# A change to a kernel

A Trainium2 kernel in Tile for eight cores. Each change is traced through the code before it is run; then its result is given, and at the end why.

## The inputs

From the reference program:

~~~python
kernel_name = 'mk_seq_postln_d2_jaxref_r8_9d0209'
~~~

The reference program's inputs, by name, type and shape, before any split over the cores:

~~~text
L0_attn_input: bfloat16 [8, 512, 128]
L0_attn_qkv: bfloat16 [128, 3, 16, 64]
L0_attn_q_bias: bfloat16 [16, 64]
L0_attn_positional: bfloat16 [32, 16, 64]
L0_attn_out_kernel: bfloat16 [1024, 128]
L0_attn_out_bias: bfloat16 [128]
L0_ffn_Wg: bfloat16 [128, 8]
L0_ffn_bg: bfloat16 [8]
L0_ffn_W1: bfloat16 [8, 128, 256]
L0_ffn_b1: bfloat16 [8, 256]
L0_ffn_W2: bfloat16 [8, 256, 128]
L0_ffn_b2: bfloat16 [8, 128]
L1_attn_wq: bfloat16 [128, 128]
L1_attn_bq: bfloat16 [128]
L1_attn_wk: bfloat16 [128, 128]
L1_attn_bk: bfloat16 [128]
L1_attn_wv: bfloat16 [128, 128]
L1_attn_bv: bfloat16 [128]
L1_attn_wo: bfloat16 [128, 128]
L1_attn_bo: bfloat16 [128]
L1_attn_wfq: bfloat16 [128, 128]
L1_attn_bfq: bfloat16 [128]
L1_attn_wfg: bfloat16 [128, 128]
L1_attn_bfg: bfloat16 [128]
L1_attn_up: bfloat16 [16, 1, 8]
L1_attn_uz: bfloat16 [16, 1, 8]
L1_ffn_gate_w: bfloat16 [128, 8]
L1_ffn_w1: bfloat16 [8, 128, 512]
L1_ffn_w2: bfloat16 [8, 512, 128]
~~~

## The kernel

This version passes the check below. Parts that the changes do not touch are left out, as marked.

~~~python
import ml_dtypes
import numpy as np
from concourse import bass, mybir
F32 = mybir.dt.float32
BF = mybir.dt.bfloat16
AF = mybir.ActivationFunctionType
ALU = mybir.AluOpType
AX = mybir.AxisListType
S_W = (3.0 * 128 * 16 * 64) ** (-0.25)
S_O = S_W * (1024 * 128) ** (-0.25)
EPS = 1e-5
CORES = ("core_a", "core_b", "hbm")
def input_shard_spec():
    return {"L0_attn_input": (CORES, None, None)}
def _const_tables():
    s, f = 512, 16
    i = np.arange(f, dtype=np.float64)
    w = 1250.0 ** (-(2 * i) / 32.0)
    t = np.arange(s, dtype=np.float64)
    ang = w[:, None] * t[None, :]
    sn, cs = np.sin(ang), np.cos(ang)
    amp = np.sqrt(2.0) * 32.0 ** (-0.5) / S_W
# ... lines 23 to 30 left out
    u2l = u2 - u2h
    one = np.ones_like(u)
    kc = np.zeros((128, s))
    for g in range(4):
        for r, row in enumerate([-2 * u2h, 4 * u, -2 * one, -2 * u2h, 4 * u, -2 * one, -2 * u2l]):
            kc[32 * g + 8 + r] = row
    ident = np.eye(128)
    tri = np.triu(np.ones((128, 128)))
    m16 = np.zeros((128, 16))
    for n in range(16):
        m16[n * 8:(n + 1) * 8, n] = 1.0
    sel = np.zeros((128, 8, 128))
    for e in range(8):
        sel[e, e, :] = 1.0
    sel = sel.reshape(128, 1024)
    parts = [("ident", ident), ("tqe", tqe), ("tqo", tqo), ("tri", tri), ("m16", m16), ("kc", kc), ("sel", sel)]
    off, cols, o = {}, [], 0
    for name, a in parts:
        off[name] = (o, a.shape[1])
        cols.append(a)
        o += a.shape[1]
    return np.concatenate(cols, 1).astype(ml_dtypes.bfloat16), off, kt.astype(ml_dtypes.bfloat16)
def kernel(tc, ins, outs, stage=None):
    nc = tc.nc
    out = outs[0]
    V, A, G, T, SP = nc.vector, nc.scalar, nc.gpsimd, nc.tensor, nc.sync
    MAN = {mybir.EngineType.PE, mybir.EngineType.Activation, mybir.EngineType.DVE}
    tab, off, kt_np = _const_tables()
    tab_d = nc.inline_tensor(tab, name="tabs")
    kt_d = nc.inline_tensor(kt_np, name="ktab")
    id32_d = nc.inline_tensor(np.eye(128, dtype=np.float32), name="id32")
    big = np.full((128, 896), -1e30)
    big[:, 0:384] = 0.0
    big[:, 384:512] = np.triu(big[:, 512:640], 1)
    neg_d = nc.inline_tensor(big.astype(ml_dtypes.bfloat16), name="neg")
    zero_d = nc.inline_tensor(np.zeros((128, 512), ml_dtypes.bfloat16), name="zeros")
    lt_d = nc.inline_tensor(np.array([[1.0 if r < c else 0.0 for r in range(8)] for c in range(8)], np.float32), name="lt")
    cst = tc.sbuf_pool(name="cst", bufs=1)
    with cst as C, tc.sbuf_pool(name="wk", bufs=2) as W, tc.psum_pool(name="ps", bufs=2) as PS:
        made = {}
        def ct(shape, dt, name):
            if name not in made:
                made[name] = C.tile(shape, dt, name=name, tag=name)
            return made[name]
        def misc(shape, dt=F32):
            return PS.tile(shape, dt, name="m", tag="m", bufs=4)
        A.preload_act_table_set("natural_log_exp_and_others")
        pid = SP.partition_id()
        x_sb = ct([128, 4, 128], BF, "x_sb")
        tabs = ct([128, tab.shape[1]], BF, "tabs_sb")
        wq = ct([128, 1024], BF, "wq")
        wk = ct([128, 1024], BF, "wk")
        wv = ct([128, 1024], BF, "wv")
        prow = ct([32, 1024], BF, "prow")
        vrow = ct([8, 128], BF, "vrow")
        vrow5 = ct([5, 128], BF, "vrow5")
        id32 = ct([128, 128], F32, "id32_sb")
        kk = ct([128, 16, 512], BF, "kk")
        kkz = ct([128, 16, 512], BF, "kkz")
        kk4 = kk[:].rearrange("x (p two) k -> x p two k", two=2)
        qkv = ins["L0_attn_qkv"][:, :, :, :].rearrange("x a n h -> x a (n h)")
        A.dma_start(out=wq[:, 0:512], in_=qkv[:, 0, 0:512])
        SP.dma_start(out=tabs[:, 0:128], in_=tab_d[:, 0:128])
        SP.dma_start(out=prow[:], in_=ins["L0_attn_positional"][:, :, :].rearrange("f n h -> f (n h)"))
        SP.dma_start(out=x_sb[:], in_=ins["L0_attn_input"][0, :, :].rearrange("(i p) d -> p i d", p=128))
        G.dma_start(out=vrow[0:8, :], in_=ins["L0_attn_q_bias"][:, :].rearrange("(p two) h -> p (two h)", two=2))
        A.dma_start(out=wk[:], in_=qkv[:, 1, :])
        SP.dma_start(out=tabs[:, 128:1152], in_=tab_d[:, 128:1152])
        def kt_fill(p0, p1, eng):
            for two in range(2):
                lo = 64 * (1 - two)
                eng.dma_start(out=kk4[lo:lo + 64, p0:p1, two, :], in_=kt_d[:, :].unsqueeze(1).to_broadcast([64, p1 - p0, 512]))
        kt_fill(0, 1, SP)
        SP.dma_start(out=wq[:, 512:1024], in_=qkv[:, 0, 512:1024])
        SP.dma_start(out=wv[:], in_=qkv[:, 2, :])
        kt_fill(1, 3, SP)
        kt_fill(3, 8, SP)
        for k, nm in enumerate(("bq", "bk", "bv")):
            G.dma_start(out=vrow5[k:k + 1, :], in_=ins["L1_attn_" + nm][:].unsqueeze(0))
        for k, nm in enumerate(("up", "uz")):
            G.dma_start(out=vrow5[3 + k:4 + k, :], in_=ins["L1_attn_" + nm][:, :, :].rearrange("n o d -> o (n d)"))
        SP.dma_start(out=tabs[:, 1152:], in_=tab_d[:, 1152:])
        SP.dma_start(out=id32[:], in_=id32_d[:, :])
        wo0 = ct([128, 8, 128], BF, "wo0")
        SP.dma_start(out=wo0[:], in_=ins["L0_attn_out_kernel"][:, :].rearrange("(c p) d -> p c d", p=128))
        row0 = ct([1, 128], BF, "row0")
        SP.dma_start(out=row0[:], in_=ins["L0_attn_out_bias"][:].unsqueeze(0))
        wgb = ct([128, 8], BF, "wgb")
        SP.dma_start(out=wgb[:], in_=ins["L0_ffn_Wg"][:, :])
        bgb = ct([1, 8], BF, "bgb")
        SP.dma_start(out=bgb[:], in_=ins["L0_ffn_bg"][:].unsqueeze(0))
        b1 = ct([128, 256], BF, "b1")
        b2 = ct([128, 128], BF, "b2")
        G.memset(b1[:], 0.0)
        G.memset(b2[:], 0.0)
        SP.dma_start(out=b1[0:8, :], in_=ins["L0_ffn_b1"][:, :])
        w1s = {}
        for nm in ("wq", "wk", "wv", "wo", "wfq", "wfg"):
            w1s[nm] = ct([128, 128], BF, "l1" + nm)
            SP.dma_start(out=w1s[nm][:], in_=ins["L1_attn_" + nm][:, :])
        r1 = {}
        for nm in ("bo", "bfq", "bfg"):
            r1[nm] = ct([1, 128], BF, "l1r" + nm)
            SP.dma_start(out=r1[nm][:], in_=ins["L1_attn_" + nm][:].unsqueeze(0))
        bpad = ct([1, 2, 4, 4, 32], BF, "bpad")
        G.memset(bpad[:], 0.0)
        SP.dma_start(out=bpad[:, 0, :, :, 0:8], in_=ins["L1_attn_bq"][:].unsqueeze(0).rearrange("o (a g d) -> o a g d", a=4, g=4))
        SP.dma_start(out=bpad[:, 1, :, :, 0:8], in_=ins["L1_attn_bk"][:].unsqueeze(0).rearrange("o (a g d) -> o a g d", a=4, g=4))
        wqp = ct([128, 4, 4, 32], BF, "wqp")
        wkp = ct([128, 4, 4, 32], BF, "wkp")
        cf = ct([128, 4, 4, 4, 32], BF, "cf")
        SP.dma_start(out=wqp[:].rearrange("x a g r -> x (a g r)"), in_=zero_d[:, :])
        SP.dma_start(out=wkp[:].rearrange("x a g r -> x (a g r)"), in_=zero_d[:, :])
        SP.dma_start(out=cf[:].rearrange("x i a g r -> x i (a g r)"), in_=zero_d[:, :].unsqueeze(1).to_broadcast([128, 4, 512]))
        SP.dma_start(out=b2[0:8, :], in_=ins["L0_ffn_b2"][:, :])
        w1 = ct([128, 8, 256], BF, "w1")
        SP.dma_start(out=w1[:], in_=ins["L0_ffn_W1"][:, :, :].rearrange("e d f -> d e f"))
        w2 = ct([128, 8, 2, 128], BF, "w2")
        SP.dma_start(out=w2[:], in_=ins["L0_ffn_W2"][:, :, :].rearrange("e (f u) d -> f e u d", u=2))
        gwb = ct([128, 8], BF, "gwb")
        SP.dma_start(out=gwb[:], in_=ins["L1_ffn_gate_w"][:, :])
        f1 = ct([128, 8, 512], BF, "f1")
        f2 = ct([128, 8, 4, 128], BF, "f2")
        ltr = ct([1, 8], F32, "ltr")
        SP.dma_start(out=ltr[:], in_=lt_d[bass.ds(pid, 1), :])
        def late_loads(after):
            for dst in (kkz[0:1, 0, 0:1], f1[0:1, 0, 0:1], f2[0:1, 0, 0, 0:1]):
                G.tensor_copy(dst, after)
            SP.dma_start(out=kkz[:], in_=zero_d[:, :].unsqueeze(1).to_broadcast([128, 16, 512]))
            SP.dma_start(out=f1[:], in_=ins["L1_ffn_w1"][:, :, :].rearrange("e d f -> d e f"))
            SP.dma_start(out=f2[:], in_=ins["L1_ffn_w2"][:, :, :].rearrange("e (f u) d -> f e u d", u=4))
        def tb(name, rows=128):
            o, n = off[name]
            return tabs[0:rows, o:o + n]
        ident, tri = tb("ident"), tb("tri")
        sel = tb("sel").rearrange("x (e c) -> x e c", e=8)
        tqs = (tb("tqe"), tb("tqo"))
        ppbd = ct([128, 8, 128], BF, "ppbd")
        V.memset(ppbd[:], 0.0)
        onesb = ct([128, 256], BF, "onesb")
        V.memset(onesb[:], 1.0)
        ones32 = ct([1, 128], F32, "ones32")
        V.memset(ones32[:], 1.0)
        epsc = ct([128, 1], F32, "epsc")
        V.memset(epsc[:], EPS)
        vx = [ct([128, 16, 65], BF, f"vx{j}") for j in range(4)]
        v1a = ct([128, 4, 16, 9], BF, "v1a")
        v1 = [v1a[:, j, :, :] for j in range(4)]
        for j in range(4):
            G.memset(vx[j][:, :, 64:65], 1.0)
            G.memset(v1[j][:, :, 8:9], 1.0)
        wqr = ct([128, 8, 4, 64], BF, "wqr")
        wq3 = wq[:].rearrange("x (p two h) -> x p two h", two=2, h=64)
        wqT = ct([128, 8, 128], BF, "wqTt")
        vcol = ct([128, 13], F32, "vcol")
        vcb = ct([128, 8], BF, "vcb0")
        bqr = ct([128, 8, 2], F32, "bqr")
        xT = ct([128, 512], BF, "xT")
        def wq_transposes(hf):
            ps = misc([128, 4, 128], BF)
            for p in range(4):
                T.transpose(ps[:, p, :], wq[:, (4 * hf + p) * 128:(4 * hf + p + 1) * 128], ident)
            V.tensor_copy(wqT[:, 4 * hf:4 * hf + 4, :], ps[:])
        def wq_copies(hf):
            A.activation(wqr[:, 4 * hf:4 * hf + 4, 0, :], wq3[:, 4 * hf:4 * hf + 4, 0, :], AF.Copy)
            A.activation(wqr[:, 4 * hf:4 * hf + 4, 3, :], wq3[:, 4 * hf:4 * hf + 4, 1, :], AF.Copy)
        def wq_fold(p0, p1):
            ps = misc([128, p1 - p0, 128])
            for p in range(p0, p1):
                T.matmul(ps[:, p - p0, :], lhsT=wqT[:, p, :], rhs=ppbd[:, p, :], start=True, stop=True)
            V.tensor_copy(wqr[:, p0:p1, 1:3, :].rearrange("x p a h -> x p (a h)"), ps[:])
        def start():
            wq_transposes(0)
            wq_copies(0)
            ps = misc([128, 8, 64])
            for p in range(8):
                T.matmul(ps[:, p, :], lhsT=prow[:, p * 128:(p + 1) * 128],
                         rhs=tabs[0:32, 0:32].unsqueeze(1).to_broadcast([32, 2, 32]), start=True, stop=True)
            A.activation(ppbd[64:128, :, 64:128], ps[64:128, :, :], AF.Copy)
            V.tensor_copy(ppbd[0:64, :, 0:64], ps[0:64, :, :])
            ps = misc([128, 512], BF)
            for i in range(4):
                T.transpose(ps[:, i * 128:(i + 1) * 128], x_sb[:, i, :], ident)
            A.activation(xT[:], ps[:], AF.Copy)
            wq_fold(0, 2)
            ps = misc([128, 8], BF)
            T.transpose(ps[:], vrow[0:8, :], tabs[0:8, 0:8])
            V.tensor_copy(vcb[:], ps[:])
            ps = misc([128, 8])
            for p in range(8):
                T.matmul(ps[64:128, p:p + 1], lhsT=ppbd[:, p, 0:64], rhs=vcb[:, p:p + 1], start=True, stop=True)
                T.matmul(ps[0:64, p:p + 1], lhsT=ppbd[:, p, 64:128], rhs=vcb[:, p:p + 1], start=True, stop=True)
            V.tensor_scalar(bqr[64:128, :, 0], ps[64:128, :], 1.0 / S_W, None, ALU.mult)
            V.tensor_scalar(bqr[0:64, :, 1], ps[0:64, :], 1.0 / S_W, None, ALU.mult)
            V.tensor_scalar(bqr[0:64, :, 0], vcb[0:64, :], 1.0 / S_W, None, ALU.mult)
            V.tensor_scalar(bqr[64:128, :, 1], vcb[64:128, :], 1.0 / S_W, None, ALU.mult)
        qr = ct([128, 16, 512], BF, "qr")
        osb = ct([128, 4, 16, 64], BF, "osb")
        rls = ct([128, 2, 4, 16], F32, "rls")
        rl, rl1 = rls[:, 0, :, :], rls[:, 1, :, :]
        def vproj(half, j):
            ps = misc([128, 512])
            T.matmul(ps[:], lhsT=xT[:, j * 128:(j + 1) * 128], rhs=wv[:, half * 512:(half + 1) * 512], start=True, stop=True)
            A.activation(vx[j][:, half * 8:half * 8 + 8, 0:64], ps[:].rearrange("t (n h) -> t n h", h=64), AF.Copy)
        def qproj(n):
            p, two = n // 2, n % 2
            ps = misc([128, 512])
            T.matmul(ps[:], lhsT=wqr[:, p, 2 * two:2 * two + 2, :].rearrange("x a h -> x (a h)"), rhs=xT[:], start=True, stop=True)
            V.scalar_tensor_tensor(qr[:, n, :], ps[:], bqr[:, p, two:two + 1], tqs[two], ALU.add, ALU.mult)
        def kproj(p):
            ps = misc([128, 512])
            T.matmul(ps[:], lhsT=wk[:, p * 128:(p + 1) * 128], rhs=xT[:], start=True, stop=True)
            if p == 0:
                A.activation(kk[0:64, 0, :], ps[0:64, :], AF.Copy)
                V.tensor_copy(kk[64:128, 1, :], ps[64:128, :])
            else:
                ks = W.tile([128, 512], BF, name="ks", tag="ks", bufs=2)
                A.activation(ks[:], ps[:], AF.Copy)
                G.tensor_copy(kk[0:64, 2 * p, :], ks[0:64, :])
                G.tensor_copy(kk[64:128, 2 * p + 1, :], ks[64:128, :])
        def score(dst, n, j, q0, q1):
            T.matmul(dst, lhsT=kk[:, n, j * 128:(j + 1) * 128], rhs=qr[:, n, q0:q1], start=True, stop=True)
        def causal(ap_list, pattern):
            G.affine_select(ap_list, ap_list, pattern=pattern, compare_op=ALU.is_ge, fill=0.0, base=0, channel_multiplier=-1)
        SC = S_W / 8.0
        units = [(0, n) for n in range(16)] + [(2, n) for n in range(16)] + [(3, n) for n in range(16)]
        def s0(u, P0):
            i, n = u
            s = P0.tile([128, 512], F32, name="S0", tag="S0", bufs=2)
            if i == 0:
                score(s[:, 0:256], n, 0, 0, 256)
                score(s[:, 256:384], n, 1, 128, 256)
            else:
                for j in range(i + 1):
                    score(s[:, j * 128:(j + 1) * 128], n, j, i * 128, (i + 1) * 128)
            return s
        def exp0(u, s):
            i, n = u
            w = 512 if i == 3 else 384
            pt = W.tile([128, 512], BF, name=("pta", "", "ptb", "ptc")[i], tag="pt", bufs=6)
            A.activation(pt[:, 0:w], s[:, 0:w], AF.Exp, scale=SC)
            if i == 0:
                causal(pt[:, 0:384].rearrange("k (c b) -> k c b", b=128)[:, 0:3:2, :], [[0, 2], [1, 128]])
            else:
                causal(pt[:, i * 128:(i + 1) * 128], [[1, 128]])
            return pt
        def pv0(u, pt, st, P0):
            i, n = u
            if i == 0:
                if n % 2 == 0:
                    st["o"] = P0.tile([128, 2, 2, 65], F32, name="o0", tag="o0", bufs=2)
                o, a = st["o"], n % 2
                T.matmul(o[:, 0, a, :], lhsT=pt[:, 0:128], rhs=vx[0][:, n, :], start=True, stop=True)
                T.matmul(o[:, 1, a, :], lhsT=pt[:, 128:256], rhs=vx[0][:, n, :], start=True, stop=False)
                T.matmul(o[:, 1, a, :], lhsT=pt[:, 256:384], rhs=vx[1][:, n, :], start=False, stop=True)
                if a == 1:
                    V.reciprocal(rl[:, 0:2, n - 1:n + 1], o[:, :, :, 64])
                    V.tensor_tensor(osb[:, 0:2, n - 1:n + 1, :], o[:, :, :, 0:64],
                                    rl[:, 0:2, n - 1:n + 1].unsqueeze(3).to_broadcast([128, 2, 2, 64]), ALU.mult)
            else:
                if n % 4 == 0:
                    st["o"] = P0.tile([128, 4, 65], F32, name="o0", tag="o0", bufs=2)
                o = st["o"]
                for j in range(i + 1):
                    T.matmul(o[:, n % 4, :], lhsT=pt[:, j * 128:(j + 1) * 128], rhs=vx[j][:, n, :], start=j == 0, stop=j == i)
                if n % 4 == 3:
                    V.reciprocal(rl[:, i, n - 3:n + 1], o[:, :, 64])
                    V.tensor_tensor(osb[:, i, n - 3:n + 1, :], o[:, :, 0:64],
                                    rl[:, i, n - 3:n + 1].unsqueeze(2).to_broadcast([128, 4, 64]), ALU.mult)
        bg = []
        def advance():
            for g in list(bg):
                if next(g, "end") == "end":
                    bg.remove(g)
        def unsafe(rs, shape):
            b0 = ct(shape, F32, "x2o_2")
            b1_ = ct(shape, F32, "x2o_3")
            bad = ct([128, 1], F32, "uns2")
            badb = ct([128, 1], BF, "uns3")
            V.tensor_scalar(b0[:], rs, 1e-25, None, ALU.is_lt)
            V.scalar_tensor_tensor(b1_[:], rs, 1e20, b0[:], ALU.is_gt, ALU.add, accum_out=bad[:])
            V.tensor_copy(badb[:], bad[:])
            return badb
        def rows(s, scale, vs, d, dst):
            mx = W.tile([128, 1], F32, name="mx", tag="mx", bufs=2)
            V.tensor_reduce(mx[:], s, AX.X, ALU.max)
            V.tensor_scalar(mx[:], mx[:], -scale, None, ALU.mult)
            pr = W.tile([128, 512], BF, name="pr", tag="pt", bufs=6)
            A.activation(pr[:], s, AF.Exp, scale=scale, bias=mx[:])
            ps = misc([128, 4, 128], BF)
            for j in range(4):
                T.transpose(ps[:, j, :], pr[:, j * 128:(j + 1) * 128], ident)
            pt = W.tile([128, 4, 128], BF, name="prT", tag="pt", bufs=6)
            V.tensor_copy(pt[:], ps[:])
            o = misc([128, d + 1])
            for j in range(4):
                T.matmul(o[:], lhsT=pt[:, j, :], rhs=vs(j), start=j == 0, stop=j == 3)
            lr = W.tile([128, 1], F32, name="lr", tag="lr", bufs=2)
            V.reciprocal(lr[:], o[:, d:d + 1])
            V.tensor_scalar(dst, o[:, 0:d], lr[:], None, ALU.mult)
        K = {}
        def prep():
            xb = ct([128, 4, 128], F32, "xb")
            ps = misc([128, 128])
            T.matmul(ps[:], lhsT=onesb[0:1, 0:128], rhs=row0[:], start=True, stop=True)
            V.tensor_tensor(xb[:], x_sb[:], ps[:].unsqueeze(1).to_broadcast([128, 4, 128]), ALU.add)
            yield
            bgB = ct([128, 8], F32, "bgB")
            ps = misc([128, 8])
            T.matmul(ps[:], lhsT=onesb[0:1, 0:128], rhs=bgb[:], start=True, stop=True)
            V.tensor_copy(bgB[:], ps[:])
            b1T = ct([128, 2, 8], F32, "b1T")
            ps = misc([128, 2, 8], BF)
            for u in range(2):
                T.transpose(ps[:, u, :], b1[0:8, bass.ds(u, 128, step=2)], tabs[0:8, 0:8])
            V.tensor_copy(b1T[:], ps[:])
            ps = misc([128, 5], BF)
            T.transpose(ps[:], vrow5[:], tabs[0:5, 0:5])
            V.tensor_copy(vcol[:, 8:13], ps[:])
            yield
            lqT = ct([128, 128], BF, "lqT")
            ps = misc([128, 128], BF)
            T.transpose(ps[:], w1s["wq"][:], ident)
            V.tensor_copy(lqT[:], ps[:])
            yield
            wc = ct([128, 128], BF, "wc")
            wgl = ct([128, 128], F32, "wgl")
            ps = misc([128, 2, 128])
            T.matmul(ps[:, 0, :], lhsT=lqT[:], rhs=w1s["wfq"][:], start=True, stop=True)
            T.matmul(ps[:, 1, :], lhsT=lqT[:], rhs=w1s["wfg"][:], start=True, stop=True)
            V.tensor_copy(wc[:], ps[:, 0, :])
            V.tensor_scalar(wgl[:], ps[:, 1, :], 1.0 / 512, None, ALU.mult)
            vb = ct([128, 5], BF, "vb")
            G.tensor_copy(vb[:], vcol[:, 8:13])
            yield
            bc_row = ct([1, 128], F32, "bc_row")
            bvo = ct([128, 128], BF, "bvo")
            G.memset(bvo[:], 0.0)
            one1 = onesb[0:1, 0:1]
            ps = misc([1, 2, 128])
            T.matmul(ps[:, 0, :], lhsT=vb[:, 0:1], rhs=w1s["wfq"][:], start=True, stop=False)
            T.matmul(ps[:, 0, :], lhsT=vb[:, 0:1], rhs=w1s["wfg"][:], start=False, stop=False)
            T.matmul(ps[:, 0, :], lhsT=one1, rhs=r1["bfq"][:], start=False, stop=False)
            T.matmul(ps[:, 0, :], lhsT=one1, rhs=r1["bfg"][:], start=False, stop=True)
            T.matmul(ps[:, 1, :], lhsT=vb[:, 2:3], rhs=w1s["wo"][:], start=True, stop=False)
            T.matmul(ps[:, 1, :], lhsT=one1, rhs=r1["bo"][:], start=False, stop=True)
            V.tensor_copy(bc_row[:], ps[:, 0, :])
            V.tensor_copy(bvo[0:1, :], ps[:, 1, :])
            yield
            upz = ct([128, 2, 16], BF, "upz")
            up1 = ct([128, 2, 16], BF, "up1")
            for k in range(2):
                V.tensor_scalar(upz[:, k, :], tb("m16"), vcol[:, 11 + k:12 + k], -2.0, ALU.mult, ALU.mult)
                V.tensor_scalar(up1[:, k, :], tb("m16"), vcol[:, 11 + k:12 + k], None, ALU.mult)
            yield
            bqk = ct([128, 8], F32, "bqk")
            ps = misc([128, 8])
            for k in range(2):
                for a in range(4):
                    T.matmul(ps[:, 4 * k + a:4 * k + a + 1], lhsT=bpad[:, k, a, :, :].rearrange("o g r -> o (g r)"), rhs=one1, start=True, stop=True)
            V.tensor_scalar(bqk[:, 0:4], ps[:, 0:4], 8.0 ** -0.5, None, ALU.mult)
            V.tensor_copy(bqk[:, 4:8], ps[:, 4:8])
            yield
            G.tensor_scalar(wqp[:, :, :, 0:8], w1s["wq"][:].rearrange("x (a g d) -> x a g d", a=4, g=4), 8.0 ** -0.5, None, ALU.mult)
            G.tensor_copy(wkp[:, :, :, 0:8], w1s["wk"][:].rearrange("x (a g d) -> x a g d", a=4, g=4))
            kcb = ct([128, 4, 512], BF, "kcb")
            for a in range(4):
                V.tensor_scalar(kcb[:, a, :], tb("kc"), bqk[:, 4 + a:5 + a], None, ALU.add)
                yield
            K.update(kcb=kcb, bgB=bgB, wqp=wqp, wkp=wkp, cf=cf, xb=xb, b1T=b1T, wc=wc, wgl=wgl,
                     bc_row=bc_row, bvo=bvo, upz=upz, up1=up1, bqk=bqk)
        def stats(pre, mv):
            st = W.tile([128, 6], F32, name="st", tag="st", bufs=4)
            V.bn_stats(st[:], pre)
            V.bn_aggr(mv, st[:])
        def rstd(rs, var):
            A.activation(rs, var, AF.Ln, bias=epsc[:])
            A.activation(rs, rs, AF.Exp, scale=-0.5)
        x1 = ct([128, 4, 128], F32, "x1")
        x2 = ct([128, 4, 128], F32, "x2")
        x2b = ct([128, 4, 128], BF, "x2b")
        x3 = ct([128, 4, 128], F32, "x3")
        x2T = ct([128, 512], BF, "x2T")
        xs = ct([128, 3], F32, "xs")
        kk1 = ct([128, 4, 512], BF, "kk1")
        def post0(tl, act, pad=True):
            nt, N, c0, tag = len(tl), 128 * len(tl), 128 * tl[0], f"_{tl[0]}"
            mv = ct([128, nt, 2], F32, "mv" + tag)
            rs = ct([128, nt], F32, "rs" + tag)
            for k, i in enumerate(tl):
                ot = W.tile([128, 8, 128], BF, name="ot", tag="ot", bufs=2)
                ps = misc([128, 8, 128], BF)
                for c in range(8):
                    T.transpose(ps[:, c, :], osb[:, i, 2 * c:2 * c + 2, :].rearrange("t n h -> t (n h)"), ident)
                yield
                if act(k):
                    A.activation(ot[:], ps[:], AF.Copy)
                else:
                    V.tensor_copy(ot[:], ps[:])
                yield
                ps = misc([128, 128])
                for c in range(8):
                    T.matmul(ps[:], lhsT=ot[:, c, :], rhs=wo0[:, c, :], start=c == 0, stop=c == 7)
                yield
                V.scalar_tensor_tensor(x1[:, i, :], ps[:], S_O, K["xb"][:, i, :], ALU.mult, ALU.add)
                stats(x1[:, i, :], mv[:, k, :])
            yield
            rstd(rs[:], mv[:, :, 1])
            yield
            for k, i in enumerate(tl):
                V.tensor_scalar(x1[:, i, :], x1[:, i, :], mv[:, k, 0:1], rs[:, k:k + 1], ALU.subtract, ALU.mult)
            yield
            xt16 = ct([128, N], BF, "xt16" + tag)
            xtl = ct([128, N], BF, "xtl" + tag)
            ps = misc([128, N])
            for k, i in enumerate(tl):
                T.transpose(ps[:, k * 128:(k + 1) * 128], x1[:, i, :], id32[:])
            yield
            A.activation(xt16[:], ps[:], AF.Copy)
            V.tensor_tensor(xtl[:], ps[:], xt16[:], ALU.subtract)
            yield
            def up(e0):
                hh = W.tile([128, 2, 2, N], BF, name="h", tag=f"hm{nt}", bufs=3)
                if nt == 2:
                    for e in (e0, e0 + 1):
                        ph = misc([128, 2, N])
                        for u in range(2):
                            T.matmul(ph[:, u, :], lhsT=w1[:, e, bass.ds(u, 128, step=2)], rhs=xt16[:], start=True, stop=True)
                        for u in range(2):
                            if act(e):
                                A.activation(hh[:, e - e0, u, :], ph[:, u, :], AF.Relu, bias=K["b1T"][:, u, e:e + 1])
                            else:
                                V.tensor_scalar(hh[:, e - e0, u, :], ph[:, u, :], K["b1T"][:, u, e:e + 1], 0.0, ALU.add, ALU.max)
                else:
                    ph = misc([128, 2, 2, N])
                    for e in (e0, e0 + 1):
                        for u in range(2):
                            T.matmul(ph[:, e - e0, u, :], lhsT=b1[:, bass.ds(u, 128, step=2)], rhs=sel[:, e, 0:N], start=True, stop=False)
                            T.matmul(ph[:, e - e0, u, :], lhsT=w1[:, e, bass.ds(u, 128, step=2)], rhs=xt16[:], start=False, stop=True)
                    if act(e0 // 2):
                        A.activation(hh[:], ph[:], AF.Relu)
                    else:
                        V.tensor_scalar(hh[:], ph[:], 0.0, None, ALU.max)
                return hh
            lg = misc([128, nt, 8])
            for k in range(nt):
                T.matmul(lg[:, k, :], lhsT=xt16[:, k * 128:(k + 1) * 128], rhs=wgb[:], start=True, stop=False)
                T.matmul(lg[:, k, :], lhsT=xtl[:, k * 128:(k + 1) * 128], rhs=wgb[:], start=False, stop=True)
            hs = {0: up(0)}
            lt = ct([128, nt, 8], F32, "lt" + tag)
            V.tensor_tensor(lt[:], lg[:], K["bgB"][:].unsqueeze(1).to_broadcast([128, nt, 8]), ALU.add)
            m8 = ct([128, nt, 8], F32, "m8" + tag)
            for k in range(nt):
                V.max(m8[:, k, :], lt[:, k, :])
            ee = ct([128, nt, 8], F32, "ee" + tag)
            V.tensor_tensor(ee[:], lt[:], m8[:, :, 0:1].to_broadcast([128, nt, 8]), ALU.subtract)
            yield
            A.activation(ee[:], ee[:], AF.Exp)
            hs[2] = up(2)
            yield
            cu = ct([128, nt, 8], F32, "cu" + tag)
            den = ct([128, nt], F32, "den" + tag)
            for k in range(nt):
                V.scalar_tensor_tensor(cu[:, k, :], lt[:, k, :], m8[:, k, 1:2], ee[:, k, :], ALU.is_ge, ALU.mult, accum_out=den[:, k:k + 1])
            V.reciprocal(den[:], den[:])
            V.tensor_tensor(cu[:], cu[:], den[:].unsqueeze(2).to_broadcast([128, nt, 8]), ALU.mult)
            def combine(e0, y):
                for e in (e0, e0 + 1):
                    for k, i in enumerate(tl):
                        if nt == 1 and e % 2 == 1:
                            if e == 1:
                                V.tensor_scalar(x2o[:], y[:, k, e - e0, :], cu[:, k, e:e + 1], None, ALU.mult)
                            else:
                                V.scalar_tensor_tensor(x2o[:], y[:, k, e - e0, :], cu[:, k, e:e + 1], x2o[:], ALU.mult, ALU.add)
                        else:
                            V.scalar_tensor_tensor(x2[:, i, :], y[:, k, e - e0, :], cu[:, k, e:e + 1],
                                                   (x1 if e == 0 else x2)[:, i, :], ALU.mult, ALU.add)
                if nt == 1 and e0 == 6:
                    V.tensor_tensor(x2[:, tl[0], :], x2[:, tl[0], :], x2o[:], ALU.add)
            x2o = ct([128, 128], F32, "x2o" + tag) if nt == 1 else None
            y = None
            for e0 in range(0, 8, 2):
                y0, y = y, misc([128, nt, 2, 128])
                for e in (e0, e0 + 1):
                    for k in range(nt):
                        T.matmul(y[:, k, e - e0, :], lhsT=sel[:, e, :], rhs=b2[:], start=True, stop=False)
                        for u in range(2):
                            T.matmul(y[:, k, e - e0, :], lhsT=hs[e0][:, e - e0, u, k * 128:(k + 1) * 128], rhs=w2[:, e, u, :],
                                     start=False, stop=u == 1)
                if e0 > 0:
                    combine(e0 - 2, y0)
                yield
                if e0 + 4 < 8:
                    hs[e0 + 4] = up(e0 + 4)
                    yield
            combine(6, y)
            for k, i in enumerate(tl):
                stats(x2[:, i, :], mv[:, k, :])
            yield
            rstd(rs[:], mv[:, :, 1])
            yield
            for k, i in enumerate(tl):
                V.tensor_scalar(x2b[:, i, :], x2[:, i, :], mv[:, k, 0:1], rs[:, k:k + 1], ALU.subtract, ALU.mult)
            yield
            ps = misc([128, N], BF)
            for k, i in enumerate(tl):
                T.transpose(ps[:, k * 128:(k + 1) * 128], x2b[:, i, :], ident)
            yield
            g = {0: 0, 2: 1, 3: 2}[tl[0]]
            A.activation(x2T[:, c0:c0 + N], ps[:], AF.Copy, accum_out=xs[:, g:g + 1])
            for k, i in enumerate(tl):
                G.tensor_scalar(x2[:, i, :], x2[:, i, :], mv[:, k, 0:1], rs[:, k:k + 1], ALU.subtract, ALU.mult)
            yield
            if tl[0] == 3:
                c_mean()
                set_up_p(0, 1)
            na = 4 // nt
            for b in range(nt):
                ps = misc([128, na, N])
                for a in range(na):
                    T.matmul(ps[:, a, :], lhsT=K["wkp"][:, na * b + a, :, :].rearrange("x g r -> x (g r)"), rhs=x2T[:, c0:c0 + N], start=True, stop=True)
                V.tensor_tensor(kk1[:, na * b:na * b + na, c0:c0 + N], ps[:], K["kcb"][:, na * b:na * b + na, c0:c0 + N], ALU.add)
                yield
# ... lines 554 to 576 left out
        def c_mean():
            ps = misc([128, 1])
            for g in range(3):
                T.matmul(ps[:], lhsT=K["wgl"][:], rhs=xs[:, g:g + 1], start=g == 0, stop=False)
            T.matmul(ps[:], lhsT=K["bc_row"][:], rhs=ones32[:, 0:1], start=False, stop=True)
            V.tensor_copy(ccol[:], ps[:])
        def set_up_p(i0, i1):
            c = slice(i0 * 128, i1 * 128)
            ps = misc([128, (i1 - i0) * 128])
            T.matmul(ps[:], lhsT=K["wc"][:], rhs=x2T[:, c], start=True, stop=True)
            V.tensor_scalar(th[:, c], ps[:], ccol[:], 15.0, ALU.add, ALU.min)
        def set_up_a(i0, i1):
            c = slice(i0 * 128, i1 * 128)
            A.activation(th[:, c], th[:, c], AF.Exp, scale=2.0)
            A.activation(th[:, c], th[:, c], AF.Ln, bias=1.0)
            A.activation(thb[:, c], th[:, c], AF.Exp, scale=-1.0)
        def set_up_b(i0, i1):
            ps = misc([128, i1 - i0, 32])
            for i in range(i0, i1):
                T.matmul(ps[:, i - i0, :], lhsT=thb[:, i * 128:(i + 1) * 128], rhs=K["upz"][:].rearrange("k a n -> k (a n)"), start=True, stop=False)
                T.matmul(ps[:, i - i0, :], lhsT=onesb[:, 0:128], rhs=K["up1"][:].rearrange("k a n -> k (a n)"), start=False, stop=True)
            t = slice(i0, i1)
            A.activation(wz[:, t, :], ps[:], AF.Exp, scale=-1.0)
            A.activation(wz[:, t, :], wz[:, t, :], AF.Ln, bias=1.0)
            A.activation(g3[:, t, 0, :], wz[:, t, 16:32], AF.Exp, scale=2.0)
            A.activation(sg[:, t, :], wz[:, t, 0:16], AF.Exp, scale=-1.0)
            V.scalar_tensor_tensor(g3[:, t, 1, :], sg[:, t, :], -0.5, g3[:, t, 0, :], ALU.add, ALU.mult)
            V.scalar_tensor_tensor(g3[:, t, 2, :], sg[:, t, :], -0.5, g3[:, t, 1, :], ALU.add, ALU.mult)
        def set_up_c(i):
            ci = K["cf"][:, i, :, :, :].rearrange("t a g r -> t r (a g)")
            V.tensor_copy(ci[:, 8:11, :], g3[:, i, :, :])
            V.tensor_tensor(ci[:, 11:14, :], g3[:, i, :, :], ci[:, 8:11, :], ALU.subtract)
            V.tensor_copy(ci[:, 14, :], g3[:, i, 0, :])
        def set_up_d(i):
            ps = misc([128, 4, 128])
            for a in range(4):
                T.matmul(ps[:, a, :], lhsT=K["wqp"][:, a, :, :].rearrange("x g r -> x (g r)"), rhs=x2T[:, i * 128:(i + 1) * 128], start=True, stop=False)
                T.matmul(ps[:, a, :], lhsT=K["cf"][:, i, a, :, :].rearrange("t g r -> t (g r)"), rhs=ident, start=False, stop=True)
            for a0, a1 in ((0, 1), (1, 4)) if i == 0 else ((0, 4),):
                V.tensor_tensor(qqa[:, i, a0:a1, :], ps[:, a0:a1, :], K["bqk"][:, a0:a1].unsqueeze(2).to_broadcast([128, a1 - a0, 128]), ALU.add)
        def set_up_rest():
            for i in (1, 2, 3):
                set_up_a(i, i + 1)
                yield
                set_up_b(i, i + 1)
                yield
                set_up_c(i)
                yield
                set_up_d(i)
                yield
# ... lines 627 to 672 left out
        def s1(t, P1):
            i, n = t // 16, t % 16
            s = P1.tile([128, 4, 128], F32, name="S1", tag="S1", bufs=3)
            for j in range(4):
                T.matmul(s[:, j, :], lhsT=kkz[:, n, j * 128:(j + 1) * 128], rhs=qq[i][:, n // 4, :], start=True, stop=True)
            return s
        def exp1(s):
            pt = W.tile([128, 4, 128], BF, name="pt1", tag="pt", bufs=6)
            A.activation(pt[:], s[:], AF.Exp)
            return pt
        def pv1(t, pt, o):
            n = t % 16
            for j in range(4):
                T.matmul(o[:, n, :], lhsT=pt[:, j, :], rhs=v1[j][:, n, :], start=j == 0, stop=j == 3)
        def evac1(i, o):
            V.reciprocal(rl1[:, i, :], o[:, :, 8])
            V.tensor_tensor(cxs[:, i, :, :], o[:, :, 0:8], rl1[:, i, :].unsqueeze(2).to_broadcast([128, 16, 8]), ALU.mult)
        def chain1(i, o=None):
            if o is not None:
# ... lines 692 to 695 left out
            cxT = W.tile([128, 128], BF, name="cxT", tag="cxT", bufs=2)
# ... lines 697 to 702 left out
            mv = W.tile([128, 1, 2], F32, name="mv", tag="mv", bufs=2)
            rs = W.tile([128, 1], F32, name="rs", tag="rs", bufs=2)
            stats(x3[:, i, :], mv[:, 0, :])
            yield
            rstd(rs[:], mv[:, :, 1])
            yield
            V.tensor_scalar(x3[:, i, :], x3[:, i, :], mv[:, 0, 0:1], rs[:, 0:1], ALU.subtract, ALU.mult)
            G.tensor_tensor(mvb[:, i, 0:1], mv[:, 0, 1:2], rs[:], ALU.mult)
            G.tensor_tensor(mvb[:, i, 0:1], mvb[:, i, 0:1], rs[:], ALU.mult)
            yield
            rstd(r0[:, i:i + 1], mvb[:, i, 0:1])
# ... lines 714 to 722 left out
            m8 = W.tile([128, 8], F32, name="n8", tag="n8", bufs=2)
            V.max(m8[:], lg[:])
            ee = W.tile([128, 8], F32, name="e1", tag="e1", bufs=2)
            V.tensor_scalar(msk[:, i, :], lg[:], m8[:, 0:1], None, ALU.is_ge)
            V.tensor_scalar(ee[:], lg[:], m8[:, 0:1], None, ALU.subtract)
            A.activation(ee[:], ee[:], AF.Exp, accum_out=pw[:, i:i + 1])
        def ffn1(i):
            def w1_(e):
                ph = misc([128, 4, 128])
                for u in range(4):
                    T.matmul(ph[:, u, :], lhsT=f1[:, e, bass.ds(u, 128, step=4)], rhs=yt16[:, i, :], start=True, stop=True)
                return ph
            def relu(e, ph):
                h = W.tile([128, 4, 128], BF, name="h1", tag="h1", bufs=4)
                if e in RELU1[i]:
                    A.activation(h[:], ph[:], AF.Relu)
                else:
                    V.tensor_scalar(h[:], ph[:], 0.0, None, ALU.max)
                return h
            hs = {0: relu(0, w1_(0)), 1: relu(1, w1_(1))}
            yield
            mp = W.tile([128, 8], F32, name="mp", tag="mp", bufs=2)
# ... lines 745 to 747 left out
            def combine(e0, y):
                for e in (e0, e0 + 1):
                    V.scalar_tensor_tensor(ysb[:, i, :], y[:, e - e0, :], mp[:, e:e + 1], (x3 if e == 0 else ysb)[:, i, :], ALU.mult, ALU.add)
# ... lines 751 to 765 left out
            st = W.tile([128, 6], F32, name="st", tag="st", bufs=4)
            V.bn_stats(st[:], ysb[:, i, :])
            V.bn_aggr(mvb[:, i, 1:3], st[:])
            rr = W.tile([128, 1], F32, name="rr", tag="rr", bufs=2)
# ... lines 770 to 776 left out
        def positions(i):
            ps = misc([128, 8])
            T.matmul(ps[:], lhsT=tri, rhs=msk[:, i, :], start=True, stop=i == 0)
            for j in range(i):
                T.matmul(ps[:], lhsT=onesb[:, 0:128], rhs=msk[:, j, :], start=False, stop=j == i - 1)
            pq = W.tile([128, 8], F32, name="pq", tag="pq", bufs=2)
            V.scalar_tensor_tensor(pq[:], ps[:], 0.0, msk[:, i, :], ALU.add, ALU.mult, accum_out=pown[:, i:i + 1])
        def counts(badb, slot, dst):
            ps = misc([1, 9])
            for i in range(4):
                T.matmul(ps[:, 0:8], lhsT=onesb[:, 0:1], rhs=msk[:, i, :], start=i == 0, stop=i == 3)
            T.matmul(ps[:, 8:9], lhsT=badb[:], rhs=onesb[:, 0:1], start=True, stop=True)
            V.tensor_copy(cnt[:], ps[:])
            inc = cc.remote_dma_broadcast_einops(dst[:], cnt[:], remote_sem=cc.sems[slot], repeat="R p f -> S p R f")
            cc.wait_inc(cc.sems[slot], inc, acquire=[dst[:]])
        def keeps(src):
            om = ct([1, 8, 8], F32, "om")
            V.tensor_tensor(om[:], src[:, :, 0:8], ltr[:].unsqueeze(2).to_broadcast([1, 8, 8]), ALU.mult)
            thr = ct([1, 8], F32, "thr")
            V.tensor_reduce(thr[:], om[:].rearrange("p r e -> p e r"), AX.X, ALU.add)
            V.tensor_scalar(thr[:], thr[:], -1.0, 160.5, ALU.mult, ALU.add)
            ps = misc([128, 8])
            T.matmul(ps[:], lhsT=ones32[:], rhs=thr[:], start=True, stop=True)
            tm = ct([128, 4, 8], F32, "tm")
            V.tensor_tensor(tm[:], ps[:].unsqueeze(1).to_broadcast([128, 4, 8]), msk[:], ALU.mult)
            V.tensor_reduce(keep[:], tm[:], AX.X, ALU.add)
            V.tensor_tensor(keep[:], keep[:], pown[:], ALU.is_gt)
        def final(i):
            V.scalar_tensor_tensor(ob[:, i, :], oA[:, i, :], keep[:, i:i + 1], oB[:, i, :], ALU.mult, ALU.add)
        def send(slot, dst, i0, i1):
            inc = cc.remote_dma_broadcast_einops(dst, ob[:, i0:i1, :].rearrange("p i d -> p (i d)"), remote_sem=cc.sems[slot], repeat="R p f -> S p R f")
            cc.wait_inc(cc.sems[slot], inc, acquire=[dst])
            for i in range(i0, i1):
                (A if i == 1 else SP).dma_start(out=out[:, i * 128:(i + 1) * 128, :].rearrange("r p d -> p r d"),
                                                in_=dst[:, :, (i - i0) * 128:(i - i0 + 1) * 128])
# ... lines 812 to 823 left out
        oall = [ct([128, 8, 384], BF, "oallA"), ct([128, 8, 128], BF, "oallB"), kk[:, 0:8, :]]
        groups = [list(range(8))]
        RELU1 = ((2, 5), (2, 5), (1, 3, 4, 5, 6, 7), (0, 1, 3, 4, 6, 7))
        bg.append(post0((3,), lambda e: e % 2 == 0))
        with tc.psum_pool(name="p1", bufs=2) as P1:
            if True:
                dm = P1.tile([128, 4, 128], F32, name="o1", tag="o1", bufs=1)
                def warm(n):
                    for r in range(n):
                        T.matmul(dm[:, r % 4, :], lhsT=ident, rhs=tb("kc")[:, 0:128], start=True, stop=True)
# ... lines 834 to 842 left out
            def with_max():
# ... lines 844 to 853 left out
                with tc.For_i(0, 4, 1) as i:
                    def at(t):
                        return t[:, bass.ds(i, 1), :].rearrange("p o k -> p (o k)")
                    ot = W.tile([128, 8, 128], BF, name="ot", tag="ot", bufs=2)
# ... lines 858 to 865 left out
                    mv = ct([128, 2], F32, "s_mv")
                    rs = ct([128, 1], F32, "s_rs")
                    V.scalar_tensor_tensor(xa[:], ps[:], S_O, at(K["xb"]), ALU.mult, ALU.add)
                    def norm(dst, src):
                        stats(src, mv[:])
                        rstd(rs[:], mv[:, 1:2])
                        G.tensor_scalar(dst, src, mv[:, 0:1], rs[:], ALU.subtract, ALU.mult)
                    norm(xa[:], xa[:])
                    xh = ct([128, 128], BF, "xt16_3")
# ... lines 875 to 889 left out
                    V.tensor_scalar(ee[:], lt[:], m8[:, 0:1], None, ALU.subtract)
                    A.activation(ee[:], ee[:], AF.Exp)
                    V.scalar_tensor_tensor(cu[:], lt[:], m8[:, 1:2], ee[:], ALU.is_ge, ALU.mult, accum_out=den[:])
                    V.reciprocal(den[:], den[:])
                    G.tensor_scalar(cu[:], cu[:], den[:], None, ALU.mult)
                    with tc.For_i(0, 8, 1) as e:
# ... lines 896 to 900 left out
                        h = W.tile([128, 2, 128], BF, name="hs", tag="pt", bufs=6)
# ... lines 902 to 928 left out
                with tc.For_i(0, 4, 1) as i:
# ... lines 930 to 932 left out
                    ww = wz[:, bass.ds(i, 1), :].rearrange("p o c -> p (o c)")
                    A.activation(ww, ps[:], AF.Exp, scale=-1.0)
                    A.activation(ww, ww, AF.Ln, bias=1.0)
                    A.activation(g3[:, bass.ds(i, 1), 0, :].rearrange("p o c -> p (o c)"), wz[:, bass.ds(i, 1), 16:32].rearrange("p o c -> p (o c)"), AF.Exp, scale=2.0)
                    A.activation(sg[:, bass.ds(i, 1), :].rearrange("p o c -> p (o c)"), wz[:, bass.ds(i, 1), 0:16].rearrange("p o c -> p (o c)"), AF.Exp, scale=-1.0)
                for k in range(2):
                    V.scalar_tensor_tensor(g3[:, :, k + 1, :], sg[:], -0.5, g3[:, :, k, :], ALU.add, ALU.mult)
# ... lines 940 to 943 left out
                with tc.For_i(0, 4, 1) as i:
                    ps = misc([128, 4, 128])
                    for a in range(4):
                        T.matmul(ps[:, a, :], lhsT=K["wqp"][:, a, :, :].rearrange("x g r -> x (g r)"), rhs=x2T[:, bass.ds(i * 128, 128)], start=True, stop=False)
                        T.matmul(ps[:, a, :], lhsT=K["cf"][:, bass.ds(i, 1), a, :, :].rearrange("t o g r -> t (o g r)"), rhs=ident, start=False, stop=True)
                    V.tensor_tensor(qqa[:, bass.ds(i, 1), :, :].rearrange("p o a c -> p (o a) c"), ps[:], K["bqk"][:, 0:4].unsqueeze(2).to_broadcast([128, 4, 128]), ALU.add)
                kkz4 = kkz[:].rearrange("x (a g) k -> x a g k", g=4)
                v14 = v1a[:].rearrange("t j (a g) d -> t j a g d", g=4)
# ... lines 952 to 960 left out
                with tc.For_i(0, 4, 1) as i:
                    def at(t):
                        return t[:, bass.ds(i, 1), :].rearrange("p o k -> p (o k)")
                    def col(t):
                        return t[:, bass.ds(i, 1)]
                    ps = misc([128, 128], BF)
                    T.transpose(ps[:], cxs[:, bass.ds(i, 1), :, :].rearrange("t o n d -> t (o n d)"), ident)
                    cxT = W.tile([128, 128], BF, name="cxT", tag="cxT", bufs=2)
# ... lines 969 to 974 left out
                    mv = ct([128, 2], F32, "s_mv")
                    rs = ct([128, 1], F32, "s_rs")
                    stats(xa[:], mv[:])
                    rstd(rs[:], mv[:, 1:2])
                    G.tensor_scalar(xa[:], xa[:], mv[:, 0:1], rs[:], ALU.subtract, ALU.mult)
                    G.tensor_copy(at(x3), xa[:])
                    G.tensor_tensor(mv[:, 1:2], mv[:, 1:2], rs[:], ALU.mult)
                    G.tensor_tensor(mv[:, 1:2], mv[:, 1:2], rs[:], ALU.mult)
                    rstd(rs[:], mv[:, 1:2])
                    G.tensor_scalar(at(oB), xa[:], rs[:], None, ALU.mult)
                    ps = misc([128, 128])
                    T.transpose(ps[:], xa[:], id32[:])
# ... lines 987 to 1001 left out
                    V.tensor_scalar(ee[:], lg[:], m8[:, 0:1], None, ALU.subtract)
                    A.activation(ee[:], ee[:], AF.Exp, accum_out=den[:])
                    G.tensor_copy(col(pw), den[:])
                    V.reciprocal(den[:], den[:])
                    G.tensor_scalar(cu[:], cu[:], den[:], None, ALU.mult)
                    with tc.For_i(0, 8, 1) as e:
# ... lines 1008 to 1010 left out
                        h = W.tile([128, 4, 128], BF, name="hs1", tag="pt", bufs=6)
# ... lines 1012 to 1016 left out
                    stats(xa[:], mv[:])
                    rstd(rs[:], mv[:, 1:2])
                    G.tensor_scalar(xa[:], xa[:], mv[:, 0:1], rs[:], ALU.subtract, ALU.mult)
                    G.tensor_tensor(at(oA), xa[:], at(oB), ALU.subtract)
                for i in range(4):
                    positions(i)
            def both(i, o):
                yield from chain1(i, o)
                if i == 2:
                    for _ in range(9):
                        yield
                yield from ffn1(i)
            bg.append(set_up_rest())
            if True:
# ... lines 1031 to 1033 left out
                for t in range(66):
# ... lines 1035 to 1038 left out
                    if t >= 2:
                        if (t - 2) % 16 == 0:
                            o = P1.tile([128, 16, 9], F32, name="o1", tag="o1", bufs=1)
# ... lines 1042 to 1081 left out
~~~

## The check

Each version is built for the chip and then run in the instruction-level simulator with its race detector on. The run must end, and the outputs must be finite and agree with the reference within bounds. A version can fail by a data race, a semaphore race, a deadlock, NaN or inf, wrong values, a read of memory that it has not written, or a refusal by the build. The simulator fills memory that was never written with NaN and refuses most reads of bytes that still belong to an earlier tile. Tile gives a tile its slot at its first write; tiles of one tag take their slots in the order in which the code first writes them, while other ready work may be reordered; a deadlock over slots is found when the kernel is built.

## Change 1, to the kernel above

~~~diff
--- before.py
+++ after.py
@@ -404,8 +404,7 @@
             V.bn_stats(st[:], pre)
             V.bn_aggr(mv, st[:])
         def rstd(rs, var):
-            A.activation(rs, var, AF.Ln, bias=epsc[:])
-            A.activation(rs, rs, AF.Exp, scale=-0.5)
+            G.tensor_scalar(rs, var, EPS, -0.5, ALU.add, ALU.pow)
         x1 = ct([128, 4, 128], F32, "x1")
         x2 = ct([128, 4, 128], F32, "x2")
         x2b = ct([128, 4, 128], BF, "x2b")
~~~

### Trace

1. The diff has one hunk, in `rstd(rs, var)`.
   - Two ScalarE instructions go: `Ln` with `bias=epsc[:]`, then `Exp` with `scale=-0.5`.
   - One GpSimd instruction replaces them: `G.tensor_scalar(rs, var, EPS, -0.5, ALU.add, ALU.pow)`.
   - It touches whatever `rs` and `var` each call passes. No pool tag, PSUM tile, shape or explicit semaphore changes.

2. Is the arithmetic the same? Before, it was exp(-0.5·ln(var + EPS)), with `V.memset(epsc[:], EPS)` supplying the bias. Now it is (var + EPS)^(-0.5). The argument order matches other uses: `V.tensor_scalar(th[:, c], ps[:], ccol[:], 15.0, ALU.add, ALU.min)` applies op0 with the first scalar, then op1 with the second. With var = 1 both forms give about 0.999995; with var = 0 both give about 316.2. A variance from `bn_aggr` is a mean of squares, so the base stays near or above 1e-5. No NaN arises, and the direct power avoids the `Exp` table error. Values hold.

3. Is any operand in PSUM, which GpSimd cannot access?
   - In `post0`, `mv` and `rs` are `ct([128, nt, 2], F32, ...)` and `ct([128, nt], F32, ...)`, both from `C`, an SBUF pool.
   - In `chain1` the first call uses `W.tile` tiles, also SBUF.
   - In the loops, `s_mv` and `s_rs` are `ct` tiles.
   - `mvb` and `r0` are allocated in left-out lines. However, `G.tensor_tensor(mvb[:, i, 0:1], mv[:, 0, 1:2], rs[:], ALU.mult)` already has GpSimd write `mvb`, so `mvb` is SBUF. The allocation of `r0` is not shown, and neither is the code after `rr`.
   No printed operand lies in PSUM.

4. Are the shapes legal? For tl = (3,) nt is 1: `mv[:, :, 1]` is [128, 1] with element step 2, and the output is [128, 1]. For a two-tile group, nt = 2: input [128, 2] at step 2, output [128, 2]. The partition axis is dim 0, and fp32 addresses are element-aligned. `mvb[:, i, 0:1]` into `r0[:, i:i + 1]` is [128, 1] to [128, 1].

5. Is `add` followed by `pow` an operation GpSimd accepts? The kernel already issues two-operation `G.tensor_scalar` with subtract and mult, so the instruction form is established. For `pow` on this engine the Trainium skill does not say. No printed line refuses it, nor does any confirm it; this stays the residual doubt.

6. Does the engine move lose an ordering? Take `post0`:
   - `stats(...)` ends with `V.bn_aggr(mv, st[:])`, which writes `mv` on VectorE.
   - `rstd` reads it on GpSimd and writes `rs`.
   - `V.tensor_scalar(x1[:, i, :], ..., rs[:, k:k + 1], ...)` reads `rs` on VectorE.
   All three are tile accesses, so Tile derives both cross-engine waits. The second `stats` in `post0` rewrites `mv` after the first rstd read, and that write-after-read is tracked too.

7. The new neighbours on GpSimd need care. In `chain1` two `G.tensor_tensor` write `mvb[:, i, 0:1]`, then the new instruction reads it. In `norm`, the new write of `rs` is followed at once by `G.tensor_scalar(dst, src, mv[:, 0:1], rs[:], ...)`. The Trainium skill warns that consecutive Pool instructions do not synchronise different Q7 cores. Here every access starts at partition 0 over 128 partitions, so each core reads only its own sixteen partitions; Tile also tracks the read-after-write on the tile.

8. Could slots deadlock? In `chain1`, `rs` has tag "rs", bufs=2. Its first writer becomes GpSimd instead of ScalarE, still at the same code position: i = 0 and 1 take the two slots, i = 2 waits for i = 0's last reader. In printed lines those readers are `V.tensor_scalar(x3...)` and two GpSimd multiplies, all written earlier. None waits on a later tile.

   `MAN` lists PE, Activation and DVE; no printed line uses it. GpSimd already serves `causal` and the x2 normalisation between those engines, and the new edges follow code order, so no printed cycle forms.

9. What remains of the removed block? `epsc` is still memset; it may merely have no reader. The removed activations carried no hand-written semaphore. The preloaded exp/ln table set still serves the other activations. Inside `with_max`, GpSimd already works in the same loops, so no engine is new there.

10. Forecast: the riskiest new access is GpSimd reading `rs` right after writing it in `norm`, closed by matching partitions and Tile's tracking. The only fault left open is a refusal of `pow` on GpSimd, which no printed line supports. A pass is expected.

Verdict before the run: it passes the check (chance of passing: 70 in 100).

### Result

The version was refused by the build.

~~~text
AssertionError: tensor_scalar on nc.gpsimd: op0=add and op1=pow must each be one of bypass, add, subtract, mult, max, min, is_equal, is_gt, is_ge, is_le, is_lt, the Pool engine's TENSOR_SCALAR op set (neuron-cc: NCC_IXCG966 "Instruction engine check failed (Pool)"; a bit-vector op pair is a Vector-engine-only form there, NCC_IBIR766). not_equal and the bit-vector ops run on nc.vector.tensor_scalar; divide, pow, mod and abs_max on neither engine's tensor_scalar
~~~

## Why change 1 failed

Another version passed the same check. Against the failing version:

~~~diff
--- before.py
+++ after.py
@@ -173,6 +173,8 @@
         V.memset(ones32[:], 1.0)
         epsc = ct([128, 1], F32, "epsc")
         V.memset(epsc[:], EPS)
+        mhalf = ct([128, 1], F32, "mhalf")
+        V.memset(mhalf[:], -0.5)
         vx = [ct([128, 16, 65], BF, f"vx{j}") for j in range(4)]
         v1a = ct([128, 4, 16, 9], BF, "v1a")
         v1 = [v1a[:, j, :, :] for j in range(4)]
@@ -404,7 +406,8 @@
             V.bn_stats(st[:], pre)
             V.bn_aggr(mv, st[:])
         def rstd(rs, var):
-            G.tensor_scalar(rs, var, EPS, -0.5, ALU.add, ALU.pow)
+            G.tensor_scalar(rs, var, EPS, None, ALU.add)
+            G.tensor_tensor(rs, rs, mhalf[:].to_broadcast(list(rs.shape)), ALU.pow)
         x1 = ct([128, 4, 128], F32, "x1")
         x2 = ct([128, 4, 128], F32, "x2")
         x2b = ct([128, 4, 128], BF, "x2b")
~~~

The build asserts on the changed line in `rstd`: `G.tensor_scalar(rs, var, EPS, -0.5, ALU.add, ALU.pow)`. The message gives the deciding rule: on `nc.gpsimd`, both operations of a `tensor_scalar` must come from bypass, add, subtract, mult, max, min, is_equal, is_gt, is_ge, is_le and is_lt. `ALU.add` is on that list; `ALU.pow` is not. The message adds that `pow` is accepted on neither engine's `tensor_scalar`, so moving the same instruction to VectorE would not be allowed either. The check concerns the instruction, its operations and the engine; the message names no shape, memory or order.

The repair splits the line. `G.tensor_scalar(rs, var, EPS, None, ALU.add)` keeps only the listed operation. `G.tensor_tensor(rs, rs, mhalf[:].to_broadcast(list(rs.shape)), ALU.pow)` carries the power in another instruction form, which that version's pass shows the build and simulator accept. The exponent becomes a tensor, filled by `V.memset(mhalf[:], -0.5)` on a `[128, 1]` SBUF tile and broadcast to the shape of `rs`. This removes the refused form while keeping (var + EPS)^(-0.5), so it cures the cause.

On a chip. The build refuses this version, so no program exists and nothing reaches a chip.

The trace in hindsight. Step 5 stopped short. It asked the right question of "`add` followed by `pow`" and kept `pow` as the residual doubt, but the only support it offered was that two-operation `G.tensor_scalar` calls make "the instruction form" established. The calls it named use subtract and mult, so they establish those operations and nothing about `pow`. The printed GpSimd `tensor_scalar` calls use only mult and subtract; no printed line of the kernel before the change uses `ALU.pow` on any engine. Its `rstd` instead built the reciprocal square root from `AF.Ln` and `AF.Exp`. That made `pow` a new operation whose legality needed support, though the exact set is stated by the message, not by a printed line. Step 10 went wrong: it ranked the GpSimd read of `rs` in `norm` as the riskiest point and forecast a pass with the doubt over `pow` still open.

Step 8 covers the printed readers of `rs` only, as it says; the left-out rest of `chain1` could not be traced. Step 2's figures for var = 1 and var = 0 recount correctly.

To carry over. When a change introduces an ALU operation into an instruction on a given engine, check that operation against that engine's set for that instruction; other operations in the same instruction form prove nothing, and on GpSimd `tensor_scalar` excludes `pow`.
